# A change to a kernel

A Trainium2 kernel in raw Bass. Each change is traced through the code before it is run; then its result is given, and at the end why.

## The kernel

This version passes the check below. Parts that the changes do not touch are left out, as marked.

~~~python
import math
from contextlib import ExitStack
import concourse.bass as bass
from concourse import mybir
ALU = mybir.AluOpType
ACT = mybir.ActivationFunctionType
AX = mybir.AxisListType
F32 = mybir.dt.float32
BF16 = mybir.dt.bfloat16
I32 = mybir.dt.int32
U16 = mybir.dt.uint16
U8 = mybir.dt.uint8
FP8 = mybir.dt.float8e4
P = 128
BANK = 512
EPS = 1e-5
LOW = 1e30
# ... lines 18 to 30 left out
class Phase:
# ... lines 32 to 41 left out
    def sbuf(self, name, shape, dtype=F32):
        return self.stack.enter_context(self.nc.sbuf_tensor(f"{self.tag}_{name}", shape, dtype))
    def psum(self, name, shape, dtype=F32):
        return self.stack.enter_context(self.nc.psum_tensor(f"{self.tag}_{name}", shape, dtype))
    def sem(self, name):
        sem = self.nc.alloc_semaphore(f"{self.tag}_{name}")
        self.taken.append(sem.num)
        return sem
    def sems(self, *names):
        return [self.sem(n) for n in names]
def norm_rows(nc, dve, step, X, Y, work, small, rsqrt_ready, sqrt_done, width):
    T = X.shape[1]
# ... lines 54 to 69 left out
            def _(pool):
                nc.gpsimd.memset(ident[:], 0.0).then_inc(zeroed, 1)
                pool.wait_ge(zeroed, 1)
                nc.gpsimd.affine_select(out=ident[:], in_=ident[:], compare_op=ALU.not_equal, fill=1.0, base=0,
                                        pattern=[[-1, P]], channel_multiplier=1).then_inc(made, 1)
                pool.wait_ge(made, 1)
def project_l0(nc, ident, x, W, a, H, WD, work, srow, scol, dcol, low, levels):
    N, D = x.shape
    T = N // P
# ... lines 79 to 94 left out
        PS = ph.psum("ps", [P, 8, BANK])
        x_in, w_in, var_ok, sqrt_ok, dve_step, xn_ok, wt_ok, wt_out, wa_ok, wa_out = ph.sems(
            "x_in", "w_in", "var_ok", "sqrt_ok", "dve_step", "xn_ok", "wt_ok", "wt_out", "wa_ok", "wa_out")
# ... lines 98 to 101 left out
            def _(sp):
                sp.dma_start(Wt[:], W).then_inc(w_in, 16)
                sp.dma_start(Wlast[:], W[D - 1:D, :].to_broadcast([P, D])).then_inc(last_in, 16)
                for s in range(2):
                    sp.dma_start(a2[:, s:s + 1], a[s * D:(s + 1) * D, :]).then_inc(w_in, 16)
                xv = x.rearrange("(t p) d -> p t d", p=P)
                for q in range(4):
                    sp.dma_start(X[:, q * T // 4:(q + 1) * T // 4, :], xv[:, q * T // 4:(q + 1) * T // 4, :]).then_inc(x_in, 16)
# ... lines 110 to 148 left out
            def _(act):
                act.wait_ge(var_ok, 1)
                nc.scalar.activation(small[:, 1, :], small[:, 2, :], ACT.Sqrt).then_inc(sqrt_ok, 1)
                for g in range(G):
                    act.wait_ge(d_ok, g + 1)
                    nc.scalar.copy(srow[:, BANK * g:BANK * g + BANK], PS[:, 4 + g % 2, :]).then_inc(d_out, 1)
# ... lines 155 to 179 left out
def project_edges(nc, ident, x, X, W_gat, att_src, att_dst, XT, tab):
    N, D = x.shape
    T = N // P
    G = T // 4
    HE = W_gat.shape[1]
    NH, NE = att_src.shape
# ... lines 186 to 193 left out
        PS = ph.psum("ps", [P, 4, BANK])
        x_in, w_in, neg_ok, exp_ok, var_ok, sqrt_ok, dve_step, y_ok = ph.sems(
            "x_in", "w_in", "neg_ok", "exp_ok", "var_ok", "sqrt_ok", "dve_step", "y_ok")
# ... lines 197 to 199 left out
            def _(sp):
                sp.dma_start(Y[:], x.rearrange("(t p) d -> p t d", p=P)).then_inc(x_in, 16)
                sp.dma_start(Wg[:], W_gat).then_inc(w_in, 16)
                for k, v in enumerate((att_src, att_dst)):
                    sp.dma_start(att[:, k, :], v.rearrange("(o h) e -> o (h e)", o=1).to_broadcast([P, HE])).then_inc(w_in, 16)
                sp.wait_ge(tab_ok, 1)
                sp.dma_start(tab.rearrange("(t p) c -> p t c", p=P), rows[:]).then_inc(tab_out, 16)
                sp.wait_ge(tab_out, 16)
# ... lines 208 to 232 left out
            def _(act):
                act.wait_ge(neg_ok, 1)
                nc.scalar.activation(E[:], E[:], ACT.Exp).then_inc(exp_ok, 1)
                act.wait_ge(var_ok, 1)
                nc.scalar.activation(small[:, 1, :], small[:, 2, :], ACT.Sqrt).then_inc(sqrt_ok, 1)
                for g in range(0, G, 2):
                    act.wait_ge(xt_ok, g + 1)
                    nc.scalar.copy(XT[:, 4 * g:4 * g + 4, :], PS[:, g % 2, :].rearrange("p (t d) -> p t d", t=4)).then_inc(exp_ok, 1)
# ... lines 241 to 265 left out
def split_rows(nc, step, pos, rows_per, inv_rows, neg_rows, gap, q_int, rest, flip, q_out, idx_out):
    step(nc.vector.tensor_scalar(q_int, pos, inv_rows, None, ALU.mult))
    step(nc.vector.scalar_tensor_tensor(out=rest, in0=q_int, scalar=neg_rows, in1=pos, op0=ALU.mult, op1=ALU.add))
# ... lines 269 to 275 stand in the diff
    GC = 8
    LMAX = rec.shape[0] // P
# ... lines 278 to 280 left out
    LOGF = NF.bit_length() - 1
    assert 1 << LOGF == NF and N % (P * NF) == 0
    with Phase(nc, "sort") as ph:
# ... lines 284 to 289 left out
        before = ph.sbuf("before", [P, P])
# ... lines 291 to 296 left out
        with Phase(nc, "pack") as pk:
# ... lines 298 to 300 left out
            S = [pk.sbuf(f"S{k}", [P, CE], I32) for k in range(2)]
            M = pk.sbuf("M", [P, CE], I32)
            iota = pk.sbuf("iota", [P, CE])
# ... lines 304 to 315 left out
            same = src
            def halves(x):
                return x.rearrange("p (h c) -> p h c", h=2)
            with nc.Block() as block:
                @block.sync
                def _(sp):
# ... lines 322 to 325 left out
                    rv = rec.rearrange("(p a t) c -> a p (t c)", p=P, a=4)
# ... lines 327 to 330 left out
                def _(pool):
# ... lines 332 to 336 left out
                    link(nc.gpsimd.iota(iotaF[:], pattern=[[1, P]], base=0, channel_multiplier=0,
                                        allow_small_or_imprecise_dtypes=True))
                    link(nc.gpsimd.memset(ones[:], 1.0))
                    for m, mult in ((tri, 1), (before, -1)):
                        link(nc.gpsimd.affine_select(out=m[:], in_=ones[:], compare_op=ALU.is_gt, fill=0.0, base=0,
                                                     pattern=[[mult, P]], channel_multiplier=-mult))
                    link(nc.gpsimd.iota(self_rec[:], pattern=[[1, NF], [0, 2]], base=0, channel_multiplier=NF))
                    link(nc.gpsimd.iota(place_no, pattern=[[0, 2], [1, HC]], base=0, channel_multiplier=0,
                                        allow_small_or_imprecise_dtypes=True))
# ... lines 346 to 442 left out
                def _(pe):
                    pe.wait_ge(cnt_ok, 1)
                    pe.wait_ge(made, 1)
                    nc.tensor.matmul(PS[:, 0, 0:1], ones[:], cnt[:], start=True, stop=True)
                    nc.tensor.transpose(PS[0:1, 1, 0:P], cnt[:], ident[:])
                    nc.tensor.transpose(PS[0:1, 1, P:2 * P], top2[:], ident[:]).then_inc(tot_ok, 1)
        with Phase(nc, "count") as pc:
# ... lines 450 to 460 left out
            hot, counted, hist_ok, tot_ok, base_ok, dve_step, zero_ok = pc.sems(
# ... lines 462 to 464 left out
            with nc.Block() as block:
                @block.vector
                def _(dve):
# ... lines 468 to 491 left out
                    step(nc.vector.tensor_tensor(start, incl, c1, ALU.subtract))
                    step(nc.vector.tensor_scalar(start1[:], start, 1.0, None, ALU.add))
# ... lines 494 to 500 stand in the diff
                def _(pe):
                    groups = pe.value_load(ctl[0:1, 0:1], min_val=1, max_val=CE // (2 * GC))
# ... lines 503 to 512 left out
                    nc.tensor.matmul(HIST[:, 0:NF], zero[:], zero[:, 0:NF], start=True, stop=False, skip_group_check=True).then_inc(counted, 2)
# ... lines 514 to 522 left out
        with Phase(nc, "place") as pp:
# ... lines 524 to 540 left out
            hot, ttd, optd, ddd, hcopy, hupd, looked, placed, dve_step, id_ok = pp.sems(
                "hot", "ttd", "optd", "ddd", "hcopy", "hupd", "looked", "placed", "dve_step", "id_ok")
            passed, end_step, plan_ok, plan_out = pp.sems("passed", "end_step", "plan_ok", "plan_out")
            STEPS = GC + GC
# ... lines 545 to 547 left out
                def _(pool):
                    for f in range(2, NF):
                        pool.indirect_dma_start(rec, bass.IndirectOffsetOnAxis(ap=self_idx[:, f:f + 1], axis=0),
                                                self_rec[:, f, :], None).then_inc(self_out, 16)
                    pool.wait_ge(self_out, 16 * (NF - 2))
                @block.sync
                def _(sp):
                    sp.wait_ge(plan_ok, 1)
                    sp.dma_start(plan, recs[:]).then_inc(plan_out, 16)
                    sp.wait_ge(plan_out, 16)
# ... lines 558 to 636 left out
def scatter_records(nc, pool, ph, rec, plan, self_idx, self_rec, ctl):
# ... lines 638 to 643 left out
    ahead_in, copied, passed = ph.sem("ahead_in"), ph.sem("part_copied"), ph.sem("scat_passed")
# ... lines 645 to 648 left out
        pool.indirect_dma_start(rec, bass.IndirectOffsetOnAxis(ap=self_idx[:, f:f + 1], axis=0),
                                self_rec[:, f, :], None).then_inc(scat[f], 16)
# ... lines 651 to 676 left out
def top_two(nc, step, score, left, sel, best, free):
    NE = score.shape[2]
    T = score.shape[1]
    src = score
    for k in range(2):
# ... lines 682 to 684 left out
        for e in range(NE):
            step(nc.vector.tensor_tensor(sel[k][:, :, e], sel[k][:, :, e], free, ALU.mult))
            if e < NE - 1:
                step(nc.vector.tensor_tensor(free, free, sel[k][:, :, e], ALU.subtract))
# ... lines 689 to 695 stand in the diff
    NH = HE // NE
    NF = N // P
    S = NH + HE
# ... lines 699 to 736 stand in the diff
                            sp.wait_ge(gt_in[b], i * (16 * CK) + 16)
                            sp.sem_inc(passed, 1)
# ... lines 739 to 744 stand in the diff
                    with sp.Fori(pairs, LMAX // (2 * CK)) as i:
                        sp.dma_start(nv[:, bass.ds(i * (2 * CK), 2 * CK), :], zeros[:]).then_inc(fill_out, 16)
                    sp.wait_ge(fill_out, filled)
                    sp.sem_inc(passed, 1)
                @block.gpsimd
                def _(pool):
                    pairs = pool.value_load(ctl[0:1, 1:2], min_val=1, max_val=LMAX // (2 * CK) - 1)
                    nc.gpsimd.memset(zeros[:], 0.0).then_inc(fill_ok, 1)
                    pool.wait_ge(firsti_ok, 1)
                    for b in range(2):
                        pool.indirect_dma_start(firstg[:, b, :], None, tab, bass.IndirectOffsetOnAxis(ap=firsti[:], axis=0)).then_inc(gt_in[b], 16)
                    with pool.Fori(0, pairs) as i:
                        for b in range(2):
                            k = 2 * i + b
                            pool.wait_ge(run_ok, k + 1)
                            pool.wait_ge(rc_in[b], i * 16 + 16)
                            pool.sem_inc(passed, 1)
                            for c in range(CK):
                                pool.indirect_dma_start(GT[b][:, c, :], None, tab,
                                                        bass.IndirectOffsetOnAxis(ap=RC[b][:, c, 1:2], axis=0)).then_inc(gt_in[b], 16)
                @block.vector
# ... lines 766 to 847 stand in the diff
            pen = pc.sbuf("pen", [S, P])
            MC = pc.sbuf("MC", [S, P + 1])
# ... lines 850 to 858 stand in the diff
                    step = Chain(dve, dve_step)
                    step(nc.vector.tensor_copy(ends[:, 0, 0:NH], state[:, 0:NH]))
                    step(nc.vector.tensor_copy(ends[:, 0, NH:S].rearrange("p (h e) -> p h e", h=NH),
                                               state[:, 0:NH].unsqueeze(2).to_broadcast([P, NH, NE])))
# ... lines 863 to 868 stand in the diff
                    step(nc.vector.tensor_tensor(pen[:, 1:P], d[:, 1:P], d[:, 0:P - 1], ALU.not_equal))
                    step(nc.vector.tensor_scalar(pen[:, 1:P], pen[:, 1:P], -LOW, None, ALU.mult))
# ... lines 871 to 876 left out
                    dve.sem_inc(ex_ok, 1)
                    dve.wait_ge(exp_ok, 1)
# ... lines 879 to 889 stand in the diff
                    for k in range(3):
                        ins = nc.tensor.transpose(PS[0:S, 0, k * P:(k + 1) * P], ends[:, k, :], ident[:])
                    ins.then_inc(turned_ok, 1)
# ... lines 893 to 912 stand in the diff
            owna = pn.sbuf("owna", [P, NF, NH])
            vl = pn.sbuf("vl", [P, NF, NH])
            cm = pn.sbuf("cm", [P, NF, NH])
            mm = pn.sbuf("mm", [P, NF, NH])
            ex = pn.sbuf("ex", [P, 3, NF, NH])
            sm = pn.sbuf("sm", [P, NF, NH])
            agg = pn.sbuf("agg", [P, NF, HE])
            tmp = pn.sbuf("tmp", [P, NF, HE])
# ... lines 921 to 925 left out
            free = pn.sbuf("free", [P, NF])
            g2 = pn.sbuf("g2", [P, 2, NF])
            same_in = pn.sem("same_in")
            par_in, dve_step, ex_ok, exp_ok, var_ok, sqrt_ok, top_ok, top_exp, gates_ok, gates_out = pn.sems(
                "par_in", "dve_step", "ex_ok", "exp_ok", "var_ok", "sqrt_ok", "top_ok", "top_exp", "gates_ok", "gates_out")
            with nc.Block() as block:
                @block.sync
                def _(sp):
                    for k, v in enumerate((b_gat, ln_gamma, ln_beta)):
                        sp.dma_start(par[:, k, :], v.rearrange("(o c) -> o c", o=1).to_broadcast([P, HE])).then_inc(par_in, 16)
                    sp.dma_start(lastrow[:], tab[N - 1:N, :].to_broadcast([P, TW])).then_inc(same_in, 16)
                    sp.dma_start(owna[:], tab.rearrange("(p f) c -> p f c", p=P)[:, :, HE + NH:TW]).then_inc(same_in, 16)
                    sp.wait_ge(gates_ok, 1)
                    sp.dma_start(gates.rearrange("(p f) e -> p f e", p=P), sc[:]).then_inc(gates_out, 16)
                    sp.wait_ge(gates_out, 16)
                @block.vector
                def _(dve):
                    step = Chain(dve, dve_step)
                    def heads(x):
                        return x.rearrange("p f (h e) -> p f h e", h=NH)
                    def over(x):
                        return x.unsqueeze(3).to_broadcast([P, NF, NH, NE])
# ... lines 948 to 954 stand in the diff
                    step(nc.vector.scalar_tensor_tensor(out=vl[:], in0=owna[:], scalar=0.2, in1=owna[:], op0=ALU.mult, op1=ALU.max))
                    step(nc.vector.tensor_scalar(free[:], repeat[:], 0.0, -LOW, ALU.is_equal, ALU.mult))
# ... lines 957 to 960 left out
                    step(nc.vector.tensor_tensor(ex[:, 1], cm[:], mm[:], ALU.subtract))
# ... lines 962 to 975 stand in the diff
                    step(nc.vector.tensor_tensor(heads(agg[:]), heads(agg[:]), over(sm[:]), ALU.mult))
# ... lines 977 to 984 left out
                    nc.vector.tensor_tensor(g2[:, 1, :], best[:, 1, :], best[:, 0, :], ALU.subtract).then_inc(top_ok, 1)
# ... lines 986 to 993 left out
                def _(act):
                    act.wait_ge(ex_ok, 1)
                    nc.scalar.activation(ex[:], ex[:], ACT.Exp).then_inc(exp_ok, 1)
                    act.wait_ge(var_ok, 1)
                    nc.scalar.activation(small[:, 1, :], small[:, 2, :], ACT.Sqrt).then_inc(sqrt_ok, 1)
                    act.wait_ge(top_ok, 1)
                    nc.scalar.activation(g2[:, 1, :], g2[:, 1, :], ACT.Exp).then_inc(top_exp, 1)
MOST_LEVELS = 1 << 18
class LoopSteps:
    def __init__(self, eng, sem, base=0):
        self.eng, self.sem, self.base, self.n = eng, sem, base, 0
# ... lines 1005 to 1008 left out
    def now(self, ins):
        self.eng.wait_ge(self.sem, self(ins))
def attend_leaky(nc, adj, adjT, H, WD, srow, scol, dcol, low, levels, prop, ident, beside):
    D = prop.shape[2]
    T = prop.shape[1] - 4
    N = T * P
# ... lines 1015 to 1022 left out
    NAT = 2
    TURN_BACK = 6
    assert C % NBUF == 0 and T % 2 == 0
    with Phase(nc, "at0") as ph:
# ... lines 1027 to 1030 left out
        flat = ph.sbuf("flat", [P, T])
# ... lines 1032 to 1048 left out
        start_ok, sum_ok, sum_out, mean_ok, mean_out, dve_step, passed = ph.sems(
            "start_ok", "sum_ok", "sum_out", "mean_ok", "mean_out", "dve_step", "passed")
        turned, relud, made, mult, agg_out, projected, res_out, ev_ok, exp_ok, q_ok, q_out = ph.sems(
            "turned", "relud", "made", "mult", "agg_out", "projected", "res_out", "ev_ok", "exp_ok", "q_ok", "q_out")
# ... lines 1053 to 1055 left out
        stored = [ph.sem(f"stored{b}") for b in range(NAT)]
# ... lines 1057 to 1059 left out
        START, AT_LEVEL, IN_BODY = 2, 8, 9
# ... lines 1061 to 1072 left out
            def _(pool):
                beside(pool, ph)
            @block.sync
            def _(sp):
                def body(l, i, q, e):
                    for c in range(C):
                        sp.wait_ge(turned, q * T + (c + 1) * JB)
                        sp.sem_inc(passed, 1)
                        for t in range(RT):
                            sp.dma_start(AD[c % NBUF][:, t, :], adj_t[i, c, t]).then_inc(in_b[c % NBUF], 16)
                nested(sp, None, body, None)
# ... lines 1084 to 1096 left out
                def copy(q, u):
                    c = u // JB
                    if u % JB == 0:
                        act.wait_ge(stored[c % NAT], q * (16 * C // NAT) + 16 * (c // NAT) + 16)
                    act.wait_ge(turned, q * T + u + 1 + NBUF * JB)
                    nc.scalar.copy(AT[c % NAT][:, u % JB, :], TP[u % NBUF][:]).then_inc(copied[0], 1)
# ... lines 1103 to 1161 left out
                def copy(q, u):
                    c = u // JB
                    if u % JB == 1:
                        dve.wait_ge(stored[c % NAT], q * (16 * C // NAT) + 16 * (c // NAT) + 16)
                    dve.wait_ge(turned, q * T + u + 1 + NBUF * JB)
                    nc.vector.tensor_copy(AT[c % NAT][:, u % JB, :], TP[u % NBUF][:]).then_inc(copied[1], 1)
# ... lines 1168 to 1259 left out
    T, D = X.shape[1], X.shape[2]
# ... lines 1261 to 1264 left out
        W = ph.sbuf("W", [HID, 2, D])
# ... lines 1266 to 1276 left out
        PS = ph.psum("ps", [P, 5, BANK])
        w_in, rep_ok, c_ok, c_out, var_ok, sqrt_ok, dve_step, h_ok, t_ok, t_out, d_ok = ph.sems(
            "w_in", "rep_ok", "c_ok", "c_out", "var_ok", "sqrt_ok", "dve_step", "h_ok", "t_ok", "t_out", "d_ok")
        ext_ok, turned_ok, diag_ok, all_ok, u_ok = ph.sems("ext_ok", "turned_ok", "diag_ok", "all_ok", "u_ok")
        with nc.Block() as block:
            @block.sync
            def _(sp):
                sp.dma_start(wcol[:], Ww.rearrange("o h -> h o")).then_inc(w_in, 16)
                sp.dma_start(W[:, 0, :], W1).then_inc(w_in, 16)
                sp.dma_start(W[:, 1, :], W2).then_inc(w_in, 16)
                sp.dma_start(bias[:, 0:1], b1.rearrange("(h o) -> h o", o=1)).then_inc(w_in, 16)
                sp.dma_start(bias[:, 1:2], bw.rearrange("(o c) -> o c", o=1).to_broadcast([P, 1])).then_inc(w_in, 16)
# ... lines 1289 to 1326 left out
            def _(act):
                act.wait_ge(var_ok, 1)
                nc.scalar.activation(small[:, 1, :], small[:, 2, :], ACT.Sqrt).then_inc(sqrt_ok, 1)
                act.wait_ge(u_ok, 1)
                nc.scalar.activation(row_w[:], row_w[:], ACT.Exp)
# ... lines 1332 to 1357 left out
    T, D = F.shape[1], F.shape[2]
    N = T * P
# ... lines 1360 to 1377 left out
        used, fin, dve_step, ev_ok, exp_ok, left_ok, part_ok, split_ok, passed = ph.sems(
            "used", "fin", "dve_step", "ev_ok", "exp_ok", "left_ok", "part_ok", "split_ok", "passed")
        in_b = [ph.sem(f"in{b}") for b in range(NBUF)]
        ones = [MB[b][:].rearrange("p j r -> p (j r)").bitcast(FP8).rearrange("p (j r) -> p j r", j=JB) for b in range(NBUF)]
        START = 2
# ... lines 1383 to 1482 left out
    T, D = X.shape[1], X.shape[2]
    GR = T // 4
    NE, HID = w1.shape[0], w1.shape[1]
# ... lines 1486 to 1498 left out
        free = ph.sbuf("free", [P, T])
        PS = ph.psum("ps", [P, 7, BANK])
        w_in, var_ok, sqrt_ok, dve_step, y_ok, t_ok, t_out, l_ok, ex_ok, exp_ok = ph.sems(
            "w_in", "var_ok", "sqrt_ok", "dve_step", "y_ok", "t_ok", "t_out", "l_ok", "ex_ok", "exp_ok")
# ... lines 1503 to 1506 left out
            def _(sp):
                sp.dma_start(rw[:], router_w).then_inc(w_in, 16)
                for dst, w in ((W13[0], w1), (W13[1], w3)):
                    for k, (o, n) in enumerate(parts):
                        sp.dma_start(dst[0:n, :, k, :], w[:, o:o + n, :].rearrange("e h c -> h e c")).then_inc(w_in, 16)
                sp.dma_start(W2[:], w2.rearrange("e c h -> c e h")).then_inc(w_in, 16)
# ... lines 1513 to 1562 left out
                def over(x, n):
                    return x.unsqueeze(2).to_broadcast([P, T, n])
# ... lines 1565 to 1589 left out
def experts(nc, tag, X, XT, G, hidden, up, down, gate=None, b1=None, b2=None, gates=None, out=None):
    T, D = X.shape[1], X.shape[2]
    GT = BANK // P
    NG = T // GT
    NE = G.shape[2]
# ... lines 1595 to 1598 left out
    with Phase(nc, tag) as ph:
# ... lines 1600 to 1610 left out
        with nc.Block() as block:
# ... lines 1612 to 1674 left out
            def _(dve):
# ... lines 1676 to 1680 left out
                def add(g, e, gx, ex):
# ... lines 1682 to 1684 left out
                    for q in range(GT):
                        t = bass.ds(gx * GT + q, 1)
                        xt = X[:, t, :].rearrange("p a d -> p (a d)")
                        ins = nc.vector.scalar_tensor_tensor(out=xt, in0=YP[:, ex % 2, q * D:(q + 1) * D],
# ... lines 1689 to 1710 left out
            def _(sp):
                sp.dma_start(up[:], W1.rearrange("e c h -> c e h")).then_inc(w_in, 16)
                for k, (o, n) in enumerate(parts):
                    sp.dma_start(down[0:n, :, k, :], W2[:, o:o + n, :].rearrange("e h c -> h e c")).then_inc(w_in, 16)
                sp.wait_ge(w_in, 16 * (1 + len(parts)))
def graph_network(nc, x, adj, L0_gnn_W, L0_gnn_a, L0_ffn_W_gat, L0_ffn_att_src, L0_ffn_att_dst, L0_ffn_b_gat,
# ... lines 1717 to 1719 left out
    N, D = x.shape
    T = N // P
    NE0, NE1 = L0_ffn_W1.shape[0], L1_ffn_w1.shape[0]
    HID0, HID1 = L0_ffn_W1.shape[2], L1_ffn_w1.shape[1]
    NH, HE = L0_ffn_att_src.shape[0], L0_ffn_b_gat.shape[0]
    CHUNK = 32
    LMAX = (-(-(L0_ffn_edge_index.shape[1] + N) // (P * CHUNK)) + 1) * CHUNK
    def dram(name, shape, dtype=F32):
        return nc.dram_tensor(name, shape, dtype).ap()
    adjT = dram("adjT", (T // 4, P, T, 4 * P), U8)
    rec = dram("rec", (P * LMAX, 2), I32)
# ... lines 1731 to 1749 stand in the diff
            H = ph.sbuf("H", [P, T, D])
            WD = ph.sbuf("WD", [P, D + 1])
# ... lines 1752 to 1757 left out
            attend_leaky(nc, adj, adjT, H, WD, srow, scol, dcol, low, levels, wide, ident,
                         beside=lambda pool, at: scatter_records(nc, pool, at, rec, plan, self_idx, self_rec, ctl))
# ... lines 1760 to 1766 stand in the diff
            down = ph.sbuf("down", [P, NE0, len(hidden_parts(HID0)), D])
            load_experts_l0(nc, L0_ffn_W1, L0_ffn_W2, up, down)
# ... lines 1769 to 1800 left out
~~~

## The check

Each version is built for the chip and then run in the instruction-level simulator with its race detector on. The run must end, and the outputs must be finite and agree with the reference within bounds. A version can fail by a data race, a semaphore race, a deadlock, NaN or inf, wrong values, a read of memory that it has not written, or a refusal by the build. The simulator fills memory that was never written with NaN and refuses most reads of bytes that still belong to an earlier tile.

## Change 1, to the kernel above

~~~diff
--- before.py
+++ after.py
@@ -269,7 +269,7 @@
     step(nc.vector.scalar_tensor_tensor(out=flip, in0=rest, scalar=0.0, in1=q_int, op0=ALU.is_lt, op1=ALU.subtract))
     step(nc.vector.scalar_tensor_tensor(out=q_out, in0=rest, scalar=rows_per, in1=flip, op0=ALU.is_ge, op1=ALU.subtract))
     return nc.vector.scalar_tensor_tensor(out=idx_out, in0=q_out, scalar=gap, in1=pos, op0=ALU.mult, op1=ALU.add)
-def sort_edges(nc, ident, edge_index, N, rec, plan, self_idx, self_rec, ctl, endi, endq, cont, repeat):
+def sort_edges(nc, ident, edge_index, N, rec, plan, self_idx, self_rec, ctl, endi, cont, repeat):
     E = edge_index.shape[1]
     CE = E // P
     NF = N // P
@@ -494,7 +494,6 @@
                     step(nc.vector.tensor_scalar(last, incl, -1.0, None, ALU.add))
                     step(split_rows(nc, step, start, Lc[:, 0:1], Lc[:, 1:2], Lc[:, 2:3], Lc[:, 3:4], wi[:], w[:, 4, :], w[:, 5, :], w[:, 6, :], self_idx[:]))
                     step(split_rows(nc, step, last, Lc[:, 0:1], Lc[:, 1:2], Lc[:, 2:3], Lc[:, 3:4], wi[:], w[:, 4, :], w[:, 5, :], w[:, 6, :], endi[:]))
-                    step(nc.vector.tensor_copy(endq[:], w[:, 6, :]))
                     step(nc.vector.scalar_tensor_tensor(out=w[:, 7, :], in0=w[:, 6, :], scalar=Lc[:, 2:3], in1=start, op0=ALU.mult, op1=ALU.add))
                     step(nc.vector.tensor_scalar(cont[:], w[:, 7, :], 0.0, None, ALU.is_lt))
                 @block.tensor
@@ -689,7 +688,7 @@
         if k == 0:
             step(nc.vector.scalar_tensor_tensor(out=left, in0=sel[0], scalar=-LOW, in1=score, op0=ALU.mult, op1=ALU.add))
             src = left
-def gate_nodes(nc, ident, rec, tab, runs, carry, ctl, endi, endq, cont, repeat, b_gat, ln_gamma, ln_beta, gates):
+def gate_nodes(nc, ident, rec, tab, runs, ctl, endi, cont, repeat, b_gat, ln_gamma, ln_beta, gates):
     N, TW = tab.shape
     NE = gates.shape[1]
     HE = b_gat.shape[0]
@@ -699,38 +698,49 @@
     W = NH + S
     LMAX = rec.shape[0] // P
     CK = 16
+    C1 = CK + 1
+    LOGF = NF.bit_length() - 1
     rv = rec.rearrange("(p t) c -> p t c", p=P)
     nv = runs.rearrange("(p t) c -> p t c", p=P)
     with Phase(nc, "gat") as ph:
         state = ph.sbuf("state", [P, W])
         lastd = ph.sbuf("lastd", [P, 1])
+        first = ph.sbuf("first", [P, 2], I32)
+        after = ph.sbuf("after", [P, 2], I32)
         with Phase(nc, "runs") as pr:
             RC = [pr.sbuf(f"RC{k}", [P, CK, 2], I32) for k in range(2)]
             GT = [pr.sbuf(f"GT{k}", [P, CK, TW]) for k in range(2)]
-            RN = [pr.sbuf(f"RN{k}", [P, CK + 1, W]) for k in range(2)]
-            HOLD = [pr.sbuf(f"HOLD{k}", [P, CK + 1, NH]) for k in range(2)]
-            DF = [pr.sbuf(f"DF{k}", [P, CK + 1]) for k in range(2)]
-            flag = pr.sbuf("flag", [P, 3, CK])
-            own = pr.sbuf("own", [P, CK, NH])
-            lg = pr.sbuf("lg", [P, CK, NH])
-            ex = pr.sbuf("ex", [P, 2, CK, NH])
-            wt = pr.sbuf("wt", [P, CK, HE])
-            first = pr.sbuf("first", [P, 2], I32)
+            RW = [pr.sbuf(f"RW{k}", [P, W, C1]) for k in range(2)]
+            RN = [pr.sbuf(f"RN{k}", [P, CK, W]) for k in range(2)]
+            HOLD = [pr.sbuf(f"HOLD{k}", [P, NH, C1]) for k in range(2)]
+            DF = [pr.sbuf(f"DF{k}", [P, C1]) for k in range(2)]
+            flag = pr.sbuf("flag", [P, CK])
+            same = pr.sbuf("same", [P, NH, C1])
+            pen = pr.sbuf("pen", [P, NH, C1])
+            own = pr.sbuf("own", [P, NH, C1])
+            sum_in = pr.sbuf("sum_in", [P, W, C1])
+            lg = pr.sbuf("lg", [P, NH, CK])
+            ex = pr.sbuf("ex", [P, 2, NH, CK])
+            decay = pr.sbuf("decay", [P, S, C1])
             firsti = pr.sbuf("firsti", [P, 1], I32)
             firstg = pr.sbuf("firstg", [P, 2, TW])
             zeros = pr.sbuf("zeros", [P, 2 * CK, W])
-            first_in, firsti_ok, rc_read, dve_step, ex_ok, exp_ok, run_ok = pr.sems(
-                "first_in", "firsti_ok", "rc_read", "dve_step", "ex_ok", "exp_ok", "run_ok")
+            first_in, after_in, after_ok, firsti_ok, rc_read, dve_step, ex_ok, exp_ok, run_ok, packed = pr.sems(
+                "first_in", "after_in", "after_ok", "firsti_ok", "rc_read", "dve_step", "ex_ok", "exp_ok", "run_ok", "packed")
             passed, fill_ok, fill_out = pr.sems("passed", "fill_ok", "fill_out")
             rc_in = [pr.sem(f"rc_in{k}") for k in range(2)]
             gt_in = [pr.sem(f"gt_in{k}") for k in range(2)]
             rn_out = [pr.sem(f"rn_out{k}") for k in range(2)]
-            START, STEPS = 6, 12 + 3 * NH + HE
+            START, STEPS = 10, 17
+            def flat(x):
+                return x.rearrange("p h c -> p (h c)")
             with nc.Block() as block:
                 @block.sync
                 def _(sp):
                     pairs = sp.value_load(ctl[0:1, 1:2], min_val=1, max_val=LMAX // (2 * CK) - 1)
                     sp.dma_start(first[:], rv[:, 0, :]).then_inc(first_in, 16)
+                    sp.wait_ge(after_ok, 1)
+                    sp.dma_start(after[0:P - 1, :], rv[1:P, 0, :]).then_inc(after_in, 16)
                     with sp.Fori(0, pairs) as i:
                         for b in range(2):
                             k = 2 * i + b
@@ -739,6 +749,7 @@
                             sp.wait_ge(rc_read, k + 1)
                             sp.sem_inc(passed, 1)
                             sp.dma_start(RC[b][:], rv[:, bass.ds(k * CK, CK), :]).then_inc(rc_in[b], 16)
+                    sp.wait_ge(after_in, 16)
                     rest = sp.value_load(ctl[0:1, 2:3], min_val=1, max_val=LMAX // (2 * CK))
                     filled = sp.snap(rest * 16)
                     sp.wait_ge(fill_ok, 1)
@@ -766,82 +777,88 @@
                 def _(dve):
                     pairs = dve.value_load(ctl[0:1, 1:2], min_val=1, max_val=LMAX // (2 * CK) - 1)
                     step = LoopSteps(dve, dve_step)
+                    now = step.now
+                    nc.vector.memset(after[:], -1).then_inc(after_ok, 1)
+                    now(nc.vector.memset(RW[1][:], 0.0))
+                    now(nc.vector.memset(RW[1][:, 0:NH, CK], -LOW))
+                    now(nc.vector.memset(same[:], 0.0))
+                    now(nc.vector.memset(pen[:], -LOW))
+                    now(nc.vector.memset(decay[:], 0.0))
+                    now(nc.vector.memset(own[:], 0.0))
+                    now(nc.vector.memset(sum_in[:], 0.0))
                     dve.wait_ge(first_in, 16)
-                    step.now(nc.vector.tensor_scalar(firsti[:], first[:, 0:1], float(N - 1), None, ALU.min))
-                    nc.vector.memset(RN[1][:, CK, 0:NH], -LOW).then_inc(firsti_ok, 1)
-                    step(nc.vector.memset(RN[1][:, CK, NH:W], 0.0))
-                    step(nc.vector.tensor_copy(DF[1][:, CK:CK + 1], first[:, 0:1]))
-                    step(nc.vector.memset(flag[:], 0.0))
+                    now(nc.vector.tensor_scalar(firsti[:], first[:, 0:1], float(N - 1), None, ALU.min))
+                    dve.sem_inc(firsti_ok, 1)
+                    now(nc.vector.tensor_copy(DF[1][:, CK:C1], first[:, 0:1]))
                     dve.wait_ge(gt_in[0], 16)
-                    step(nc.vector.tensor_copy(HOLD[1][:, CK, :], firstg[:, 0, HE + NH:TW]))
-                    step.now(nc.vector.memset(own[:], 0.0))
-                    nc.vector.memset(lg[:], 0.0).then_inc(rc_read, 2)
-                    nc.vector.memset(ex[:], 0.0).then_inc(run_ok, 2)
-                    for b in range(2):
-                        dve.sem_inc(rn_out[b], 1)
-                    assert step.n == START
+                    now(nc.vector.tensor_copy(HOLD[1][:, :, CK], firstg[:, 0, HE + NH:TW]))
+                    dve.sem_inc(rc_read, 2)
+                    dve.sem_inc(run_ok, 2)
+                    dve.sem_inc(packed, 2)
+                    assert step.n == START, step.n
                     with dve.Fori(0, pairs) as i:
                         step = LoopSteps(dve, dve_step, START + i * (2 * STEPS))
                         now = step.now
                         for b in range(2):
                             k = 2 * i + b
                             dve.wait_ge(rc_in[b], i * 16 + 16)
-                            dve.wait_ge(rn_out[b], i * 16 + 1)
-                            nc.vector.tensor_copy(DF[b][:, 1:CK + 1], RC[b][:, :, 0]).then_inc(rc_read, 1)
-                            step(nc.vector.tensor_copy(DF[b][:, 0:1], DF[1 - b][:, CK:CK + 1]))
-                            now(nc.vector.tensor_copy(RN[b][:, 0, :], RN[1 - b][:, CK, :]))
-                            now(nc.vector.tensor_tensor(flag[:, 0, :], DF[b][:, 1:CK + 1], DF[b][:, 0:CK], ALU.not_equal))
-                            step(nc.vector.tensor_scalar(flag[:, 1, :], flag[:, 0, :], -1.0, 1.0, ALU.mult, ALU.add))
-                            step(nc.vector.tensor_scalar(flag[:, 2, :], flag[:, 0, :], -LOW, None, ALU.mult))
+                            step(nc.vector.tensor_copy(DF[b][:, 0:1], DF[1 - b][:, CK:C1]))
+                            now(nc.vector.tensor_copy(DF[b][:, 1:C1], RC[b][:, :, 0]))
+                            dve.sem_inc(rc_read, 1)
+                            now(nc.vector.tensor_tensor(flag[:], DF[b][:, 1:C1], DF[b][:, 0:CK], ALU.not_equal))
+                            step(nc.vector.tensor_scalar(same[:, :, 1:C1], flag[:].unsqueeze(1).to_broadcast([P, NH, CK]), -1.0, 1.0, ALU.mult, ALU.add))
+                            step(nc.vector.tensor_scalar(pen[:, :, 1:C1], flag[:].unsqueeze(1).to_broadcast([P, NH, CK]), -LOW, None, ALU.mult))
+                            step(nc.vector.tensor_copy(own[:, :, 0], HOLD[1 - b][:, :, CK]))
+                            step(nc.vector.tensor_copy(sum_in[:, :, 0], RW[1 - b][:, :, CK]))
                             dve.wait_ge(gt_in[b], i * (16 * CK) + 16 * CK + 16)
-                            now(nc.vector.tensor_tensor(own[:], GT[b][:, :, HE + NH:TW],
-                                                        flag[:, 0, :].unsqueeze(2).to_broadcast([P, CK, NH]), ALU.mult))
-                            for h in range(NH):
-                                a = step(nc.vector.tensor_tensor_scan(HOLD[b][:, 1:CK + 1, h], flag[:, 1, :], own[:, :, h],
-                                                                      HOLD[1 - b][:, CK, h:h + 1], ALU.mult, ALU.add))
-                            dve.wait_ge(dve_step, a)
-                            now(nc.vector.tensor_tensor(own[:], GT[b][:, :, HE:HE + NH], HOLD[b][:, 1:CK + 1, :], ALU.add))
-                            now(nc.vector.scalar_tensor_tensor(out=lg[:], in0=own[:], scalar=0.2, in1=own[:], op0=ALU.mult, op1=ALU.max))
-                            for h in range(NH):
-                                a = step(nc.vector.tensor_tensor_scan(RN[b][:, 1:CK + 1, h], flag[:, 2, :], lg[:, :, h],
-                                                                      RN[1 - b][:, CK, h:h + 1], ALU.add, ALU.max))
-                            dve.wait_ge(dve_step, a)
-                            step(nc.vector.tensor_tensor(ex[:, 0, :, :], lg[:], RN[b][:, 1:CK + 1, 0:NH], ALU.subtract))
-                            now(nc.vector.tensor_tensor(ex[:, 1, :, :], RN[b][:, 0:CK, 0:NH],
-                                                        flag[:, 2, :].unsqueeze(2).to_broadcast([P, CK, NH]), ALU.add))
-                            now(nc.vector.tensor_tensor(ex[:, 1, :, :], ex[:, 1, :, :], RN[b][:, 1:CK + 1, 0:NH], ALU.subtract))
+                            now(nc.vector.tensor_tensor(own[:, :, 1:C1], GT[b][:, :, HE + NH:TW].rearrange("p c h -> p h c"),
+                                                        flag[:].unsqueeze(1).to_broadcast([P, NH, CK]), ALU.mult))
+                            now(nc.vector.tensor_tensor_scan(flat(HOLD[b][:]), flat(same[:]), flat(own[:]),
+                                                             0.0, ALU.mult, ALU.add))
+                            now(nc.vector.tensor_tensor(lg[:], GT[b][:, :, HE:HE + NH].rearrange("p c h -> p h c"), HOLD[b][:, :, 1:C1], ALU.add))
+                            now(nc.vector.scalar_tensor_tensor(out=sum_in[:, 0:NH, 1:C1], in0=lg[:], scalar=0.2, in1=lg[:], op0=ALU.mult, op1=ALU.max))
+                            dve.wait_ge(packed, k + 1)
+                            now(nc.vector.tensor_tensor_scan(flat(RW[b][:, 0:NH, :]), flat(pen[:]), flat(sum_in[:, 0:NH, :]),
+                                                             0.0, ALU.add, ALU.max))
+                            step(nc.vector.tensor_tensor(ex[:, 0], sum_in[:, 0:NH, 1:C1], RW[b][:, 0:NH, 1:C1], ALU.subtract))
+                            now(nc.vector.tensor_tensor(ex[:, 1], RW[b][:, 0:NH, 0:CK], pen[:, :, 1:C1], ALU.add))
+                            now(nc.vector.tensor_tensor(ex[:, 1], ex[:, 1], RW[b][:, 0:NH, 1:C1], ALU.subtract))
                             dve.sem_inc(ex_ok, 1)
                             dve.wait_ge(exp_ok, k + 1)
-                            now(nc.vector.tensor_tensor(wt[:].rearrange("p c (h e) -> p c h e", h=NH),
-                                                        GT[b][:, :, 0:HE].rearrange("p c (h e) -> p c h e", h=NH),
-                                                        ex[:, 0, :, :].unsqueeze(3).to_broadcast([P, CK, NH, NE]), ALU.mult))
-                            for c in range(S):
-                                h = c if c < NH else (c - NH) // NE
-                                new = ex[:, 0, :, h] if c < NH else wt[:, :, c - NH]
-                                ins = nc.vector.tensor_tensor_scan(RN[b][:, 1:CK + 1, NH + c], ex[:, 1, :, h], new,
-                                                                   RN[1 - b][:, CK, NH + c:NH + c + 1], ALU.mult, ALU.add)
-                                a = step(ins)
-                            dve.wait_ge(dve_step, a)
+                            now(nc.vector.tensor_tensor(sum_in[:, 2 * NH:W, 1:C1].rearrange("p (h e) c -> p h e c", h=NH),
+                                                        GT[b][:, :, 0:HE].rearrange("p c (h e) -> p h e c", h=NH),
+                                                        sum_in[:, NH:2 * NH, 1:C1].unsqueeze(2).to_broadcast([P, NH, NE, CK]), ALU.mult))
+                            now(nc.vector.tensor_tensor_scan(flat(RW[b][:, NH:W, :]), flat(decay[:]), flat(sum_in[:, NH:W, :]),
+                                                             0.0, ALU.mult, ALU.add))
                             dve.sem_inc(run_ok, 1)
                         assert step.n == 2 * STEPS, step.n
-                    nc.vector.tensor_copy(state[:], RN[1][:, CK, :])
-                    nc.vector.tensor_copy(lastd[:], DF[1][:, CK:CK + 1])
+                    nc.vector.tensor_copy(state[:], RW[1][:, :, CK])
+                    nc.vector.tensor_copy(lastd[:], DF[1][:, CK:C1])
                 @block.scalar
                 def _(act):
                     pairs = act.value_load(ctl[0:1, 1:2], min_val=1, max_val=LMAX // (2 * CK) - 1)
-                    stored = act.snap(pairs * 16 + 1)
+                    stored = act.snap(pairs * 16 + 16)
+                    for b in range(2):
+                        act.sem_inc(rn_out[b], 16)
                     with act.Fori(0, pairs) as i:
                         for b in range(2):
                             k = 2 * i + b
                             act.wait_ge(ex_ok, k + 1)
-                            nc.scalar.activation(ex[:], ex[:], ACT.Exp).then_inc(exp_ok, 1)
+                            nc.scalar.activation(sum_in[:, NH:2 * NH, 1:C1], ex[:, 0], ACT.Exp)
+                            nc.scalar.activation(decay[:, 0:NH, 1:C1], ex[:, 1], ACT.Exp)
+                            nc.scalar.activation(decay[:, NH:S, 1:C1].rearrange("p (h e) c -> p h e c", h=NH),
+                                                 ex[:, 1].unsqueeze(2).to_broadcast([P, NH, NE, CK]), ACT.Exp).then_inc(exp_ok, 1)
                             act.wait_ge(run_ok, k + 3)
-                            act.dma_start(nv[:, bass.ds(k * CK, CK), :], RN[b][:, 1:CK + 1, :]).then_inc(rn_out[b], 16)
+                            act.wait_ge(rn_out[b], i * 16 + 16)
+                            nc.scalar.copy(RN[b][:], RW[b][:, :, 1:C1].rearrange("p w c -> p c w")).then_inc(packed, 1)
+                            act.wait_ge(packed, k + 3)
+                            act.sem_inc(passed, 1)
+                            act.dma_start(nv[:, bass.ds(k * CK, CK), :], RN[b][:]).then_inc(rn_out[b], 16)
                     for b in range(2):
                         act.wait_ge(rn_out[b], stored)
                         act.sem_inc(passed, 1)
         RE = ph.sbuf("RE", [P, NF, W])
-        CE = ph.sbuf("CE", [P, NF, 2 * S])
+        CE = ph.sbuf("CE", [P, 2 * S, NF])
         with Phase(nc, "carry") as pc:
             ends = pc.sbuf("ends", [P, 3, S])
             turned = pc.sbuf("turned", [S, 3, P])
@@ -850,9 +867,17 @@
             VC = pc.sbuf("VC", [S, P + 1])
             ex = pc.sbuf("ex", [S, 2, P])
             back = pc.sbuf("back", [P, 2 * S])
+            count = pc.sbuf("count", [P, P])
+            node = pc.sbuf("node", [P, 2], I32)
+            nodef = pc.sbuf("nodef", [P, 2])
+            final = pc.sbuf("final", [P, 1])
+            part_hot = pc.sbuf("part_hot", [P, P])
+            off_hot = pc.sbuf("off_hot", [P, NF])
+            spread = pc.sbuf("spread", [P, 2 * S, NF])
             PS = pc.psum("ps", [P, 2, BANK])
-            dve_step, ends_ok, turned_ok, ex_ok, exp_ok, handed_ok, back_ok, back_sb, carry_out, run_in, carry_in = pc.sems(
-                "dve_step", "ends_ok", "turned_ok", "ex_ok", "exp_ok", "handed_ok", "back_ok", "back_sb", "carry_out", "run_in", "carry_in")
+            CP = pc.psum("cp", [P, 2 * S, NF])
+            dve_step, ends_ok, turned_ok, ex_ok, exp_ok, handed_ok, back_ok, spread_ok, placed, run_in, counted = pc.sems(
+                "dve_step", "ends_ok", "turned_ok", "ex_ok", "exp_ok", "handed_ok", "back_ok", "spread_ok", "placed", "run_in", "counted")
             with nc.Block() as block:
                 @block.vector
                 def _(dve):
@@ -863,6 +888,13 @@
                     step(nc.vector.tensor_copy(ends[:, 1, :], state[:, NH:W]))
                     step(nc.vector.tensor_copy(ends[:, 2, :], lastd[:].to_broadcast([P, S])))
                     nc.vector.memset(pen[:, 0:1], -LOW).then_inc(ends_ok, 1)
+                    step(nc.vector.tensor_scalar(node[:, 0:1], first[:, 0:1], LOGF, None, ALU.arith_shift_right))
+                    step(nc.vector.tensor_scalar(node[:, 1:2], first[:, 0:1], NF - 1, None, ALU.bitwise_and))
+                    step(nc.vector.tensor_copy(nodef[:], node[:]))
+                    step(nc.vector.tensor_tensor(final[:], first[:, 0:1], after[:, 0:1], ALU.not_equal))
+                    dve.wait_ge(counted, 1)
+                    step(nc.vector.tensor_scalar(part_hot[:], count[:], nodef[:, 0:1], final[:], ALU.is_equal, ALU.mult))
+                    step(nc.vector.tensor_scalar(off_hot[:], count[:, 0:NF], nodef[:, 1:2], None, ALU.is_equal))
                     dve.wait_ge(turned_ok, 1)
                     step(nc.vector.tensor_copy(turned[:], PS[0:S, 0, 0:3 * P].rearrange("p (k m) -> p k m", k=3)))
                     m, v, d = turned[:, 0, :], turned[:, 1, :], turned[:, 2, :]
@@ -879,11 +911,15 @@
                     step(nc.vector.tensor_tensor(ex[:, 0, :], ex[:, 0, :], v, ALU.mult))
                     nc.vector.tensor_tensor_scan(VC[:, 1:P + 1], ex[:, 1, :], ex[:, 0, :], 0.0, ALU.mult, ALU.add).then_inc(handed_ok, 1)
                     dve.wait_ge(back_ok, 1)
-                    nc.vector.tensor_copy(back[:], PS[:, 1, 0:2 * S]).then_inc(back_sb, 1)
+                    step(nc.vector.tensor_copy(back[:], PS[:, 1, 0:2 * S]))
+                    nc.vector.tensor_tensor(spread[:], back[:].unsqueeze(2).to_broadcast([P, 2 * S, NF]),
+                                            off_hot[:].unsqueeze(1).to_broadcast([P, 2 * S, NF]), ALU.mult).then_inc(spread_ok, 1)
                 @block.scalar
                 def _(act):
                     act.wait_ge(ex_ok, 1)
                     nc.scalar.activation(ex[:], ex[:], ACT.Exp).then_inc(exp_ok, 1)
+                    act.wait_ge(placed, 1)
+                    nc.scalar.copy(CE[:], CP[:])
                 @block.tensor
                 def _(pe):
                     pe.wait_ge(ends_ok, 1)
@@ -893,20 +929,18 @@
                     pe.wait_ge(handed_ok, 1)
                     nc.tensor.transpose(PS[:, 1, 0:S], MC[:, 0:P], ident[0:S, 0:S])
                     nc.tensor.transpose(PS[:, 1, S:2 * S], VC[:, 0:P], ident[0:S, 0:S]).then_inc(back_ok, 1)
-                @block.sync
-                def _(sp):
-                    sp.wait_ge(back_sb, 1)
-                    sp.dma_start(carry, back[:]).then_inc(carry_out, 16)
-                    sp.wait_ge(carry_out, 16)
+                    pe.wait_ge(spread_ok, 1)
+                    CB = BANK // NF
+                    for c in range(0, 2 * S, CB):
+                        ins = nc.tensor.matmul(CP[:, c:c + CB, :], part_hot[:], spread[:, c:c + CB, :], start=True, stop=True)
+                    ins.then_inc(placed, 1)
                 @block.gpsimd
                 def _(pool):
+                    nc.gpsimd.iota(count[:], pattern=[[1, P]], base=0, channel_multiplier=0,
+                                   allow_small_or_imprecise_dtypes=True).then_inc(counted, 1)
                     for f in range(NF):
                         pool.indirect_dma_start(RE[:, f, :], None, runs, bass.IndirectOffsetOnAxis(ap=endi[:, f:f + 1], axis=0)).then_inc(run_in, 16)
-                    pool.wait_ge(carry_out, 16)
-                    for f in range(NF):
-                        pool.indirect_dma_start(CE[:, f, :], None, carry, bass.IndirectOffsetOnAxis(ap=endq[:, f:f + 1], axis=0)).then_inc(carry_in, 16)
                     pool.wait_ge(run_in, 16 * NF)
-                    pool.wait_ge(carry_in, 16 * NF)
         with Phase(nc, "node") as pn:
             par = pn.sbuf("par", [P, 3, HE])
             lastrow = pn.sbuf("lastrow", [P, TW])
@@ -948,7 +982,7 @@
                     def row(k):
                         return par[:, k, :].unsqueeze(1).to_broadcast([P, NF, HE])
                     step(nc.vector.tensor_scalar(free[:], cont[:], LOW, -LOW, ALU.mult, ALU.add))
-                    step(nc.vector.tensor_tensor(cm[:], CE[:, :, 0:NH], free[:].unsqueeze(2).to_broadcast([P, NF, NH]), ALU.add))
+                    step(nc.vector.tensor_tensor(cm[:], CE[:, 0:NH, :].rearrange("p c f -> p f c"), free[:].unsqueeze(2).to_broadcast([P, NF, NH]), ALU.add))
                     step(nc.vector.tensor_tensor(mm[:], RE[:, :, 0:NH], cm[:], ALU.max))
                     dve.wait_ge(same_in, 32)
                     step(nc.vector.tensor_tensor(owna[:], owna[:], lastrow[:, HE:HE + NH].unsqueeze(1).to_broadcast([P, NF, NH]), ALU.add))
@@ -962,14 +996,14 @@
                     dve.sem_inc(ex_ok, 1)
                     dve.wait_ge(exp_ok, 1)
                     step(nc.vector.tensor_tensor(sm[:], RE[:, :, NH:2 * NH], ex[:, 0], ALU.mult))
-                    step(nc.vector.tensor_tensor(cm[:], CE[:, :, S:S + NH], ex[:, 1], ALU.mult))
+                    step(nc.vector.tensor_tensor(cm[:], CE[:, S:S + NH, :].rearrange("p c f -> p f c"), ex[:, 1], ALU.mult))
                     step(nc.vector.tensor_tensor(sm[:], sm[:], cm[:], ALU.add))
                     step(nc.vector.tensor_tensor(vl[:], ex[:, 2], repeat[:].unsqueeze(2).to_broadcast([P, NF, NH]), ALU.mult))
                     step(nc.vector.tensor_tensor(sm[:], sm[:], vl[:], ALU.add))
                     step(nc.vector.tensor_scalar(sm[:], sm[:], 1e-16, None, ALU.add))
                     step(nc.vector.reciprocal(sm[:], sm[:]))
                     step(nc.vector.tensor_tensor(heads(agg[:]), heads(RE[:, :, 2 * NH:W]), over(ex[:, 0]), ALU.mult))
-                    step(nc.vector.tensor_tensor(heads(tmp[:]), heads(CE[:, :, S + NH:2 * S]), over(ex[:, 1]), ALU.mult))
+                    step(nc.vector.tensor_tensor(heads(tmp[:]), CE[:, S + NH:2 * S, :].rearrange("p (h e) f -> p f h e", h=NH), over(ex[:, 1]), ALU.mult))
                     step(nc.vector.tensor_tensor(agg[:], agg[:], tmp[:], ALU.add))
                     step(nc.vector.tensor_tensor(heads(tmp[:]), over(vl[:]), heads(lastrow[:, 0:HE].unsqueeze(1).to_broadcast([P, NF, HE])), ALU.mult))
                     step(nc.vector.tensor_tensor(agg[:], agg[:], tmp[:], ALU.add))
@@ -1731,19 +1765,17 @@
     plan = dram("plan", (P, L0_ffn_edge_index.shape[1] // P + 16, 3), I32)
     tab = dram("tab", (N, HE + 2 * NH))
     runs = dram("runs", (P * LMAX, 2 * NH + HE))
-    carry = dram("carry", (P, 2 * (NH + HE)))
     gates0 = dram("gates0", (N, NE0))
     with Phase(nc, "top") as top:
         ident = top.sbuf("ident", [P, P])
         ctl = top.sbuf("ctl", [1, 4], I32)
         repeat = top.sbuf("repeat", [P, T])
         endi = top.sbuf("endi", [P, T], I32)
-        endq = top.sbuf("endq", [P, T], I32)
         cont = top.sbuf("cont", [P, T])
         make_identity(nc, ident)
         self_idx = top.sbuf("self_idx", [P, T], I32)
         self_rec = top.sbuf("self_rec", [P, T, 2], I32)
-        sort_edges(nc, ident, L0_ffn_edge_index, N, rec, plan, self_idx, self_rec, ctl, endi, endq, cont, repeat)
+        sort_edges(nc, ident, L0_ffn_edge_index, N, rec, plan, self_idx, self_rec, ctl, endi, cont, repeat)
         wide = top.sbuf("X", [P, T + 4, D])
         X = wide[:, 4:, :]
         with Phase(nc, "g0") as ph:
@@ -1760,7 +1792,7 @@
         with Phase(nc, "f0") as ph:
             XT = ph.sbuf("XT", [P, T, D])
             project_edges(nc, ident, x, X, L0_ffn_W_gat, L0_ffn_att_src, L0_ffn_att_dst, XT, tab)
-            gate_nodes(nc, ident, rec, tab, runs, carry, ctl, endi, endq, cont, repeat, L0_ffn_b_gat, L0_ffn_ln_gamma,
+            gate_nodes(nc, ident, rec, tab, runs, ctl, endi, cont, repeat, L0_ffn_b_gat, L0_ffn_ln_gamma,
                        L0_ffn_ln_beta, gates0)
             G = ph.sbuf("G", [P, T, NE0])
             up = ph.sbuf("up", [P, NE0, HID0])
~~~

### Trace

1. Hunks in order.
 - `sort_edges` drops `endq`, its copy and its parameter.
 - `gate_nodes` drops `carry` and `endq`. `first` moves up to `ph`, and `after` is new there.
 - The run buffers become head-major: `RW [P, W, C1]`, `HOLD`, `same`, `pen`, `own`, `sum_in`, `decay`, `ex`. `RN` becomes a packed staging buffer. Semaphores `after_in`, `after_ok` and `packed` are new. `START, STEPS = 10, 17`.
 - SP loads `after` and later waits for it.
 - The DVE loop uses four flattened scans in place of per-column ones.
 - ACT makes three Exp writes, packs into `RN`, and stores it.
 - `carry`: a one-hot matmul into PSUM `CP` replaces the DRAM `carry` and its gathers. `CE` becomes `[P, 2S, NF]`.
 - `node` reads `CE` transposed. DRAM `carry` and SBUF `endq` go.

2. Removed names. `endq` has no remaining use in the printed lines, and `w[:, 6, :]` is still read by the next line. The removed SP block waited on `back_sb` and `carry_out`; both served only the DRAM round trip. The pool wait on `carry_in` covered the old gathers into `CE`, which are gone too. `run_in` is still waited.

3. Step counts. Prologue: `after` goes to `after_ok` uncounted. Counted are RW, RW, same, pen, decay, own, sum_in (7), firsti 8, DF 9, HOLD 10, which equals START. Body: DF, DF, flag (3), same, pen, own0, sum_in0 (7), own 8, scan 9, lg 10, leaky 11, scan 12, three `ex` (15), product 16, scan 17. Two bodies make 34, as the assert requires.

4. Does a flattened scan leak from one head into the next? For `HOLD` and the sums, column 0 of `same` and `decay` is zeroed, and later writes cover only `1:C1`, so the state at column 0 becomes 0·prev + carry. For the maximum, `pen[..., 0]` is -LOW: max(prev - 1e30, carry). With an initial carry of -1e30 and ordinary prev, the result is -1e30; with a real carry it is the carry. The columns `own[:, :, 0]` and `sum_in[:, :, 0]` are refreshed each chunk from column CK of the other buffer. No head leaks.

5. First chunk: `DF[1][CK]` is `first`, so the first flag is 0. The held value is the gathered own term. The max is max(-1e30, lg) = lg, decay is exp(-1e30 - lg) = 0, and the new weight is exp(0). Where a flag is 1, `ex[:, 1]` is about -1e30 or -2e30, so exp gives 0 and no inf appears. Every scan writes its whole region, so `RW[0]` and `HOLD[0]` are defined before their column CK is read.

6. `packed`, on paper. DVE adds 2 before the loop. Chunk 0 waits for 1, chunk 1 for 2: both met. Chunk 2 waits for 3, i.e. the copy of chunk 0 out of `RW[0]`; chunk 3 waits for 4, the copy of chunk 1. In general k+1 means copies through k-2. ACT waits for k+3 after its own copy k. No other increment can stand in, because copies are in order and follow `run_ok`.

7. `rn_out[b]`. ACT adds 16 itself, then waits for `i * 16 + 16`. At i = 0 its own increment meets this; at i = 1, 32 needs the whole DMA of i = 0; the last wait is `pairs * 16 + 16`. One DMA is in flight per semaphore, so partial counts of two DMAs cannot mix. The Trainium skill, on DMA, advises a dedicated semaphore that is 0 at first use. Here 16 is added first by the very engine that later issues the DMA, so every wait still names a full count.

8. `RN[b]` is written only after that wait and is read by the DMA only after `packed` reaches k+3. `RW[b]` is read by ACT after `run_ok` reaches k+3, which DVE raises after a `now` on the last scan. DVE meanwhile only reads `RW[b]` for the next carry.

9. Three activations, with the increment only on the third. Can DVE read the first's output early? The Trainium skill, on PSUM, calls the ScalarE queue strict FIFO; it says that engine-attached updates fire on completion of their instruction, and does not spell out completion order of two ACT instructions. The third instruction also covers the largest region. ACT's targets, `sum_in[:, NH:2*NH, 1:C1]` and `decay[..., 1:C1]`, are last read in chunk k-1 before its `now` returned. DVE touches neither region between `ex_ok` and `exp_ok`. A small residue remains.

10. Deadlock? DVE chunk k needs copy k-2; copy k-2 needs `run_ok` of k-2 and the DMA of k-4; exp k follows copy k-1, which needs only chunk k-1. The chain always runs backward. SP waits for `after_ok`, but has already issued the `first` load that DVE later needs, and `after_ok` is DVE's first instruction. The pool waits `run_ok >= k + 1`, which 2 + (k-1) gives. `rc_read` follows the same count.

11. `after`: the memset of -1 precedes the DMA by `after_ok`; the DMA fills 0..126, and 127 keeps -1. SP waits `after_in` before the block ends, and its readers are in the next block.

12. Carry placement. The carry entering partition q belongs to `first[q]` when that node continues into q. `final` keeps q only if the next partition begins with another node, so the run ends in q, which was the meaning of `endq`. The target is partition `first >> LOGF`, offset `first & (NF - 1)`, matching "(p f)". At most one q hits each node. Unhit nodes get 0 instead of some carry; `free` adds -LOW where `cont` is 0, so `ex[:, 1]` is 0. The filler id is in left-out lines; `min` with N-1 suggests ids at or above N, which match no `count` below 128.

13. Matmul: out[m, (c, f)] is the sum of `part_hot[q, m] * spread[q, c, f]`. `CB * NF` is 512 with NF a power of two, so each piece fills one bank exactly. All 2S rows are written before `placed`. `spread` is finite, so zeros stay zero. `PS` takes two whole banks; the CP total cannot be formed without the shapes.

14. Operands: pointer scalars `nodef` and `final` are both fp32; every pattern has at most three free dimensions; the two PSUM reads are by DVE and ACT. `counted` orders the pool's iota before DVE reads `count`. `CE` is read in the following phase, after the block ends, as `state` is. SBUF grows by a few hundred bytes times W; the total cannot be formed.

15. Forecast: no failing line was found. The riskiest new access is DVE overwriting `RW[b]` while ACT still packs it, closed by `dve.wait_ge(packed, k + 1)`. Residual risk lies in the unprinted shapes (PSUM and SBUF room) and the three activations of step 9. A pass is expected.

Verdict before the run: it passes the check (chance of passing: 80 in 100).

### Result

The version passed the check.

## Why change 1 passed

A near version failed with a semaphore race:

~~~text
SemaphoreRace: DVE (I-4654) waits for semaphore $100 runs_first_in >= 16, which can be met by SP (I-4418) (incremented it to 16) and also by SP (I-4420) (incremented it to 32): on hardware the wait may pass after either.
~~~

From that version to this one:

~~~diff
--- before.py
+++ after.py
@@ -726,6 +726,6 @@
             firstg = pr.sbuf("firstg", [P, 2, TW])
             zeros = pr.sbuf("zeros", [P, 2 * CK, W])
-            first_in, after_ok, firsti_ok, rc_read, dve_step, ex_ok, exp_ok, run_ok, packed = pr.sems(
-                "first_in", "after_ok", "firsti_ok", "rc_read", "dve_step", "ex_ok", "exp_ok", "run_ok", "packed")
+            first_in, after_in, after_ok, firsti_ok, rc_read, dve_step, ex_ok, exp_ok, run_ok, packed = pr.sems(
+                "first_in", "after_in", "after_ok", "firsti_ok", "rc_read", "dve_step", "ex_ok", "exp_ok", "run_ok", "packed")
             passed, fill_ok, fill_out = pr.sems("passed", "fill_ok", "fill_out")
             rc_in = [pr.sem(f"rc_in{k}") for k in range(2)]
@@ -741,5 +741,5 @@
                     sp.dma_start(first[:], rv[:, 0, :]).then_inc(first_in, 16)
                     sp.wait_ge(after_ok, 1)
-                    sp.dma_start(after[0:P - 1, :], rv[1:P, 0, :]).then_inc(first_in, 16)
+                    sp.dma_start(after[0:P - 1, :], rv[1:P, 0, :]).then_inc(after_in, 16)
                     with sp.Fori(0, pairs) as i:
                         for b in range(2):
@@ -750,5 +750,5 @@
                             sp.sem_inc(passed, 1)
                             sp.dma_start(RC[b][:], rv[:, bass.ds(k * CK, CK), :]).then_inc(rc_in[b], 16)
-                    sp.wait_ge(first_in, 32)
+                    sp.wait_ge(after_in, 16)
                     rest = sp.value_load(ctl[0:1, 2:3], min_val=1, max_val=LMAX // (2 * CK))
                     filled = sp.snap(rest * 16)
~~~

The place most easily broken is the DVE's `dve.wait_ge(first_in, 16)`, which guards the read of `first` for `firsti`. SP now issues two loads near it: `first`, then `after[0:P - 1, :]` once `after_ok` is 1. DVE raises `after_ok` with its memset of `after`, before it waits for `first_in`, so the second load can be in flight while DVE waits. What keeps the wait exact is `.then_inc(after_in, 16)`: `first_in` has one producer, and the second load is awaited by `sp.wait_ge(after_in, 16)` before the block ends.

The near version put both loads on `first_in` and waited there for 32. Its message says DVE (I-4654) waiting for `first_in >= 16` can be met by SP I-4418 (to 16) and by SP I-4420 (to 32); by the order of the code these are likely the `first` and `after` loads. The Trainium skill's DMA page gives the reason: a load's 16 comes from separate engine completions, so with two loads in flight on one semaphore, 16 may be a mixture and `first` may not have fully landed. That the checker refuses such a wait comes from the message. A chip run of either version: not run.

The loop keeps its other new hand-offs apart with `packed` and the `rn_out[b]` wait before each store.

The trace in hindsight. Steps 6, 7 and 8 close the loop's hand-offs correctly. Step 11 treats `after` but never asks why its load needs a semaphore apart from `first_in`, which is what the near version got wrong; step 7 applies that rule only to `rn_out`.

Step 1, "four flattened scans": each chunk has three, for `HOLD`, the maximum and the sums, as step 3's own list shows (scans 9, 12 and 17).

Step 5, "about -1e30 or -2e30": a -1e30 predecessor exists only at the first record, where the flag is 0, so flagged places are near -1e30. Step 10, "`after_ok` is DVE's first instruction": `dve.value_load` stands before it. Its "which needs only chunk k-1" leaves out the `rn_out[b]` wait, by which copy k-1 also needs the store of chunk k-3. The deadlock argument still holds.

Step 12's filler id rests on left-out lines and a guess. The pass settles the space doubts of steps 13 and 14 for the build, and step 9's three activations for the simulator only.

To carry over. When a change adds a second DMA beside one whose semaphore another engine awaits at 16, check whether both can be in flight at that wait; if so, give each its own semaphore, or order the second DMA after that wait or after the first DMA's completion.
